# A change to a kernel

A Trainium2 kernel in Tile. Each change is traced through the code before it is run; then its result is given, and at the end why.

## The inputs

From the reference program:

~~~python
kernel_name = 'mk_adj_preln_d2_adj_512_3d8471'
def setup_inputs(seed: int = 0):
    np.random.seed(seed)
    _w = jnp.asarray
    def _rec_inputs():
        import jax
        import jax.numpy as jnp
        _gk = jax.random.key(seed)
        x = -0.0003929 + 0.9999 * jax.random.normal(jax.random.fold_in(_gk, 1), (64, 256, 512), jnp.float32)
        _a = jax.random.bernoulli(jax.random.fold_in(_gk, 2), 0.0625, (256, 256))
        _a = jnp.logical_or(_a, jnp.swapaxes(_a, -1, -2))
        _a = jnp.logical_or(_a, jnp.eye(256, dtype=bool))
        _af = _a.astype(jnp.float32)
        _af = _af * jax.random.uniform(jax.random.fold_in(_gk, 3), (256, 256), jnp.float32, 0.05, 1)
        adj = _af
        return x, adj
    x, adj = _rec_inputs()
    def _L0_gnn_setup():
        import jax, jax.numpy as jnp
        import numpy as np
        B, N, D, O = (8, 4096, 512, 512)
        key = jax.random.key(seed)
        k1, k2, k3, k4 = jax.random.split(key, 4)
        x = jax.random.normal(k1, (B, N, D), dtype=jnp.float32)
        adj = jax.random.uniform(k2, (N, N), dtype=jnp.float32)
        weight = jax.random.normal(k3, (D, O), dtype=jnp.float32) * 0.02
        bias = jax.random.normal(k4, (O,), dtype=jnp.float32) * 0.02
        return {'x': x, 'adj': adj, 'weight': weight, 'bias': bias}
    _L0_gnn_all = _L0_gnn_setup()
    _L0_gnn_in = {k: v for k, v in _L0_gnn_all.items() if k in ('weight', 'bias', )}
    del _L0_gnn_all
    def _L1_gnn_setup():
        import jax, jax.numpy as jnp
        import numpy as np
        B, N, D, H = (4, 2048, 512, 8)
        HD = D // H
        key = jax.random.key(seed)
        ks = jax.random.split(key, 10)
        x = jax.random.normal(ks[0], (B, N, D), dtype=jnp.float32)
        adj = (jax.random.uniform(ks[1], (N, N)) < 0.1).astype(jnp.float32)
        s = 1.0 / np.sqrt(D)
        Wq = jax.random.normal(ks[2], (D, D), dtype=jnp.float32) * s
        Wk = jax.random.normal(ks[3], (D, D), dtype=jnp.float32) * s
        Wv = jax.random.normal(ks[4], (D, D), dtype=jnp.float32) * s
        Wo = jax.random.normal(ks[5], (D, D), dtype=jnp.float32) * s
        bq = jnp.zeros((D,), jnp.float32)
        bk = jnp.zeros((D,), jnp.float32)
        bv = jnp.zeros((D,), jnp.float32)
        bo = jnp.zeros((D,), jnp.float32)
        return {'x': x, 'adj': adj, 'Wq': Wq, 'bq': bq, 'Wk': Wk, 'bk': bk, 'Wv': Wv, 'bv': bv, 'Wo': Wo, 'bo': bo}
    _L1_gnn_all = _L1_gnn_setup()
    _L1_gnn_in = {k: v for k, v in _L1_gnn_all.items() if k in ('Wq', 'bq', 'Wk', 'bk', 'Wv', 'bv', 'Wo', 'bo', )}
    del _L1_gnn_all
    return {
        "x": x,
        "adj": adj,
        "L0_gnn_weight": _L0_gnn_in["weight"],
        "L0_gnn_bias": _L0_gnn_in["bias"],
        "L1_gnn_Wq": _L1_gnn_in["Wq"],
        "L1_gnn_bq": _L1_gnn_in["bq"],
        "L1_gnn_Wk": _L1_gnn_in["Wk"],
        "L1_gnn_bk": _L1_gnn_in["bk"],
        "L1_gnn_Wv": _L1_gnn_in["Wv"],
        "L1_gnn_bv": _L1_gnn_in["bv"],
        "L1_gnn_Wo": _L1_gnn_in["Wo"],
        "L1_gnn_bo": _L1_gnn_in["bo"],
    }
~~~

## The kernel

This version passes the check below. Parts that the changes do not touch are left out, as marked.

~~~python
from contextlib import ExitStack
import concourse.bass as bass
import concourse.tile as tile
from concourse import mybir
from concourse.masks import make_identity
from concourse._compat import with_exitstack
F32 = mybir.dt.float32
I32 = mybir.dt.int32
AF = mybir.ActivationFunctionType
ALU = mybir.AluOpType
AX = mybir.AxisListType
P = 128
# ... lines 13 to 41 left out
def general_path(tc, x, adj, w0, b0, wq, bq, wk, bk, wv, bv, wo, bo, out):
    nc = tc.nc
    B, N, D = x.shape
    H, HD = 8, D // 8
    DC, NT, HP = D // P, N // P, H // 2
    with ExitStack() as ctx:
# ... lines 48 to 50 left out
        small = ctx.enter_context(tc.tile_pool(name="g_small", bufs=2))
        psum = ctx.enter_context(tc.tile_pool(name="g_psum", bufs=1, space=bass.MemoryType.PSUM))
# ... lines 53 to 69 left out
        pa = psum.tile([P, NT, N], F32, tag="mm", name="g_pa", bufs=2)
# ... lines 71 to 78 left out
        def body(i):
            xt = act.tile([P, NT, D], F32, name="g_xt")
# ... lines 81 to 86 left out
            for t in range(NT):
                nc.scalar.activation(h[:, t, :], xt[:, t, :], AF.Relu, bias=nb[:, t:t + 1], scale=rs[:, t:t + 1])
            nc.gpsimd.tensor_tensor(xt, xt, b0_r[:, None, :].to_broadcast([P, NT, D]), op=ALU.add)
            yT = act.tile([P, DC, N], F32, name="g_yT")
            for d in range(DC):
                ps = psum.tile([P, N], F32, tag="mm", name=f"g_py{d}", bufs=2)
# ... lines 93 to 95 left out
                nc.scalar.copy(yT[:, d, :], ps)
            x1 = act.tile([P, NT, D], F32, name="g_x1")
            mv = small.tile([P, NT, 2], F32, name="g_mv1")
            for t in range(NT):
                ps = psum.tile([P, D], F32, tag="mm", name=f"g_pw{t}", bufs=2)
                for d in range(DC):
                    nc.tensor.matmul(ps, yT[:, d, t * P:(t + 1) * P], w0_sb[:, d, :],
                                     start=(d == 0), stop=(d == DC - 1))
                nc.vector.tensor_tensor(x1[:, t, :], ps, xt[:, t, :], op=ALU.add)
                moments(nc, small, mv, t, x1[:, t, :], "g1")
            rs, nb = norm_scales(nc, small, mhalf, mv, "g1")
            h1T = act.tile([P, DC, N], F32, name="g_h1T")
            for t in range(NT):
                h1 = act.tile([P, D], F32, name="g_h1")
                nc.scalar.activation(h1, x1[:, t, :], AF.Relu, bias=nb[:, t:t + 1], scale=rs[:, t:t + 1])
                ps = psum.tile([P, DC, P], F32, tag="mm", name=f"g_ph{t}", bufs=2)
                for d in range(DC):
                    nc.tensor.transpose(ps[:, d, :], h1[:, d * P:(d + 1) * P], ident)
                nc.vector.tensor_copy(h1T[:, :, t * P:(t + 1) * P], ps)
            nc.gpsimd.tensor_tensor(x1, x1, bo_r[:, None, :].to_broadcast([P, NT, D]), op=ALU.add)
            qk = []
            for w, bias, n in ((wq_sb, bq_c, "q"), (wk_sb, bk_c, "k")):
                o = act.tile([P, HP, N], F32, name=f"g_{n}T")
                for m in range(HP):
                    ps = psum.tile([P, N], F32, tag="mm", name=f"g_p{n}{m}", bufs=2)
                    for d in range(DC):
                        nc.tensor.matmul(ps, w[:, d, m * P:(m + 1) * P], h1T[:, d, :],
                                         start=(d == 0), stop=(d == DC - 1))
                    nc.scalar.activation(o[:, m, :], ps, AF.Identity, bias=bias[:, m:m + 1])
                qk.append(o)
            v = act.tile([P, NT, D], F32, name="g_v")
            for t in range(NT):
                ps = psum.tile([P, D], F32, tag="mm", name=f"g_pv{t}", bufs=2)
                for d in range(DC):
                    nc.tensor.matmul(ps, h1T[:, d, t * P:(t + 1) * P], wv_sb[:, d, :],
                                     start=(d == 0), stop=(d == DC - 1))
                nc.vector.tensor_tensor(v[:, t, :], ps, bv_r, op=ALU.add)
            oT = act.tile([P, HP, N], F32, name="g_oT")
            for hp in range(HP):
# ... lines 135 to 141 left out
                nc.vector.scalar_tensor_tensor(a.rearrange("p (j t) m -> p j (t m)", j=2), ps, SCALE, mask_b,
                                               op0=ALU.mult, op1=ALU.add)
                nmax = small.tile([P, 2 * NT], F32, name="g_nmax")
                nc.vector.tensor_reduce(nmax, a, AX.X, ALU.max, negate=True)
                den = small.tile([P, 2 * NT], F32, name="g_den")
                for i4 in range(2 * NT):
                    nc.scalar.activation(a[:, i4, :], a[:, i4, :], AF.Exp, bias=nmax[:, i4:i4 + 1],
                                         accum_out=den[:, i4:i4 + 1])
                rden = small.tile([P, 2 * NT], F32, name="g_rden")
                nc.vector.reciprocal(rden, den)
                for i4 in range(2 * NT):
                    nc.gpsimd.tensor_scalar(a[:, i4, :], a[:, i4, :], rden[:, i4:i4 + 1], None, op0=ALU.mult)
                po = psum.tile([P, N], F32, tag="po", name=f"g_po{hp}")
                aT = att.tile([P, 2, NT, N], F32, tag="aT", name=f"g_aT{hp}")
                for j in range(2):
                    ps = psum.tile([P, NT, N], F32, tag="mm", name=f"g_tr{hp}{j}", bufs=2)
# ... lines 158 to 161 left out
                    nc.scalar.copy(aT[:, j], ps)
# ... lines 163 to 166 left out
            for t in range(NT):
                ps = psum.tile([P, D], F32, tag="mm", name=f"g_pp{t}", bufs=2)
# ... lines 169 to 171 left out
                nc.vector.tensor_tensor(x1[:, t, :], ps, x1[:, t, :], op=ALU.add)
# ... lines 173 to 192 left out
):
    nc = tc.nc
    B, N, D = x.shape
    H, HD = 8, D // 8
    DC = D // P
    NT = N // P
    GB = 2
    T = GB * NT
    GN = GB * N
    NG = B // GB
    HQ = 2
    HF = D // 2
    assert (N, D, HD, GN) == (256, 512, 64, 512)
    keep = ctx.enter_context(tc.tile_pool(name="keep", bufs=1))
    stats = keep.tile([P, 2, NG * HQ], F32, name="stats")
# ... lines 208 to 211 left out
    xpool = main.enter_context(tc.tile_pool(name="x", bufs=4))
    act = main.enter_context(tc.tile_pool(name="act", bufs=1))
    tmp = main.enter_context(tc.tile_pool(name="tmp", bufs=3))
    small = main.enter_context(tc.tile_pool(name="small", bufs=4))
    psum = main.enter_context(tc.tile_pool(name="psum", bufs=1, space=bass.MemoryType.PSUM))
    main.enter_context(tc.manual_schedule())
    free_banks, bank_of = list(range(8)), {}
    def bank(shape, name):
        i = free_banks.pop(0)
        t = psum.tile(shape, F32, tag=f"bank{i}", name=name)
        bank_of[id(t)] = (i, t)
        return t
    def give(t):
        free_banks.append(bank_of.pop(id(t))[0])
    clock, later, entered = [0], [], [0]
    def after(delay, fn, *args):
        entered[0] += 1
        later.append((clock[0] + delay, entered[0], fn, args))
    def tick():
# ... lines 231 to 233 left out
        for _, _, fn, args in due:
            fn(*args)
    X, H0, Q, K, V, OT = {}, {}, {}, {}, {}, {}
# ... lines 237 to 239 left out
    def blocks_of(xt, i, k):
        return xt[32 * i:32 * i + 32, k * NT:(k + 1) * NT, :]
    def load(g):
        X[g] = xpool.tile([P, T, D], F32, tag="x", name=f"x_{g}")
        for k in range(GB):
            for i in range(NI):
                nc.sync.dma_start(blocks_of(X[g], i, k), by_block(x[g * GB + k], i))
    def quarter(xt, i, k):
        return xt[:, k * NT:(k + 1) * NT, i * HF:(i + 1) * HF]
    X1 = [dram.tile([GB, N, D], F32, name=f"residual_{g}") for g in range(NG)]
    HT = [dram.tile([P, DC, NI, GB, N // NI], F32, name=f"hidden_{g}") for g in range(NG)]
    load(0)
    adj_r = tmp.tile([P, NT, N], F32, tag="u", name="adj_r")
# ... lines 253 to 263 left out
    def turn_adjacency():
        adj_p = tmp.tile([P, NT, N], F32, tag="u", name="adj_p")
# ... lines 266 to 268 left out
        pa = bank([P, NT, N], "pa")
        for t in range(NT):
            for u in range(NT):
                nc.tensor.transpose(pa[:, t, u * P:(u + 1) * P],
                                    adj_p[:, u, t * P:(t + 1) * P], ident)
        nc.vector.tensor_copy(adjT, pa)
        give(pa)
# ... lines 276 to 278 left out
    top_b = top[:, None, :].to_broadcast([P, 2 * NT, N])
    def masks():
        adj_sb = tmp.tile([P, NT, N], F32, tag="u", name="adj_sb")
        nc.sync.dma_start(adj_sb, adj.rearrange("(t p) m -> p t m", p=P))
        yield
        pm = bank([P, NT, N], "pm")
# ... lines 285 to 287 left out
        nc.vector.tensor_scalar(maskT, pm, -1.0, 1.0, op0=ALU.mult, op1=ALU.add)
        give(pm)
        yield
        nc.vector.tensor_scalar(maskT, maskT, MASKED, None, op0=ALU.mult)
        yield
        nc.vector.tensor_scalar(adj_sb, adj_sb, -1.0, 1.0, op0=ALU.mult, op1=ALU.add)
        yield
        nc.vector.tensor_scalar(adj_sb, adj_sb, MASKED, None, op0=ALU.mult)
        yield
        rowmax = small.tile([P, NT], F32, tag="rowmax", name="rowmax", bufs=1)
        nc.vector.tensor_reduce(rowmax, adj_sb, AX.X, ALU.max)
        spread = tmp.tile([P, NT, P], F32, tag="u", name="spread")
        nc.vector.tensor_copy(spread, rowmax[:, :, None].to_broadcast([P, NT, P]))
        yield
        pt = bank([P, N], "pt")
        for t in range(NT):
            nc.tensor.transpose(pt[:, t * P:(t + 1) * P], spread[:, t, :], ident)
        nc.vector.tensor_copy(top, pt)
        give(pt)
    L1 = {}
    def load_layer1(n):
        w, bias = {"q": (wq, bq), "k": (wk, bk), "v": (wv, bv), "o": (wo, bo)}[n]
        if n in "qk":
            L1[n] = load_weight(nc, const, w, f"w{n}_sb"), load_column(nc, const, bias, f"b{n}_c")
        elif n == "v":
            L1[n] = load_weight(nc, const, w, "wv_sb"), None
        else:
            bv_c = const.tile([P, DC], F32, name="bv_c")
            wo_sb = const.tile([P, DC, D], F32, name="wo_sb")
# ... lines 317 to 322 left out
            L1[n] = wo_sb, load_row(nc.sync, const, bias, "bo_r"), bv_c
    def out_bias():
        wo_sb, bo_r, bv_c = L1["o"]
        bvb = tmp.tile([P, DC, P], F32, tag="u", name="bvb")
        nc.vector.tensor_copy(bvb, bv_c[:, :, None].to_broadcast([P, DC, P]))
        yield
        ps = bank([P, D], "pbo")
        for d in range(DC):
            nc.tensor.matmul(ps, bvb[:, d, :], wo_sb[:, d, :], start=(d == 0), stop=(d == DC - 1))
        nc.vector.tensor_tensor(bo_r, ps, bo_r, op=ALU.add)
        give(ps)
    W = {}
    def weight_sums(eng, w, n, spread=None):
        def part(i, j):
            return w[:, 2 * j:2 * j + 2, i * HF:(i + 1) * HF]
        s = {m: const.tile([P, 2, HF], F32, name=f"w{n}_{m}") for m in ("s1", "s2", "s4")}
        ops = ((s["s1"], part(1, 0), part(1, 1), ALU.add), (s["s2"], s["s1"], part(0, 0), ALU.subtract),
               (part(1, 0), part(0, 0), part(1, 0), ALU.subtract), (s["s4"], part(0, 1), s["s2"], ALU.subtract))
        for i, (o, p, q, op) in enumerate(ops):
            todo = lambda o=o, p=p, q=q, op=op: eng.tensor_tensor(o, p, q, op=op)
            if spread is None:
                todo()
            else:
                after(spread[i], todo)
        W[n] = dict(s, a11=part(0, 0), a12=part(0, 1), a22=part(1, 1), s3=part(1, 0))
    class Halves:
        def __init__(self, name, tokens, which):
            self.tokens = tokens
            self.t = {n: act.tile([P, 2, N], F32, tag=f"{n}{which}", name=f"{n}_{name}")
                      for n in ("t1", "t2", "t3", "t4")}
        def operand(self, n, c=slice(0, 2)):
            if n[0] == "t":
                return self.t[n][:, c, :]
            j, k = int(n[1]) - 1, int(n[2]) - 1
            return self.tokens[k][:, 2 * j:2 * j + 2, :][:, c, :]
        def sums(self, eng, which=("t1", "t2", "t3", "t4"), c=slice(0, 2)):
            args = {"t1": ("b12", "b11"), "t2": ("b22", "t1"), "t3": ("b22", "b12"), "t4": ("b21", "t2")}
            for n in which:
                p, q = args[n]
                eng.tensor_tensor(self.t[n][:, c, :], self.operand(p, c), self.operand(q, c), op=ALU.subtract)
    def product(ps, s, a, halves, b, by_token, start=True, stop=True):
        for m in range(2):
            for c in range(2):
                w, y = s[a][:, c, :], halves.operand(b, c)
# ... lines 367 to 413 stand in the diff
        for a in ONCE:
# ... lines 415 to 424 stand in the diff
        def __init__(self, x, t):
            self.x, self.t = x, t
        def operand(self, n):
            if n[0] == "t":
                return self.t[..., {"t1": 0, "t3": 1, "t2": 2, "t4": 3}[n], :]
            return self.x[..., int(n[1]) - 1, int(n[2]) - 1, :]
        def sums(self, eng):
            t, op = self.t, ALU.subtract
# ... lines 433 to 503 stand in the diff
        n = T // batches
        h = []
        def scales(i):
            h.append(norm_scales(nc, small, mhalf, mv[:, i * n:(i + 1) * n, :], f"0_{g}_{i}"))
            if i == 0:
                H0[g] = act.tile([P, T, D], F32, tag="h", name=f"h_{g}", bufs=2)
        def relu(t):
            rs, nb = h[t // n]
            nc.scalar.activation(H0[g][:, t, :], xt[:, t, :], AF.Relu,
                                 bias=nb[:, t % n:t % n + 1], scale=rs[:, t % n:t % n + 1])
        def bias(t):
            nc.gpsimd.tensor_tensor(xt[:, t, :], xt[:, t, :], b0_r, op=ALU.add)
        for t in range(T):
            after(moments_at[t], moments, nc, small, mv, t, xt[:, t, :], f"0_{g}")
            if (t + 1) % n == 0:
                after(scales_at[t // n], scales, t // n)
            after(relus_at[t], relu, t)
            after(biases_at[t], bias, t)
    def layer0(g):
        xt, h = X.pop(g), H0.pop(g)
        yT = act.tile([P, DC, GN], F32, tag=f"yT{g % 2}", name=f"yT_{g}")
        halves = Halves(f"y_{g}", [yT[:, :, k * N:(k + 1) * N] for k in range(GB)], g % 2 if g < NG - 1 else 0)
        pss = {}
        def adjacency(d, b):
            if d not in pss:
                pss[d] = bank([P, GN], f"py_{g}_{d}")
            for k in range(NT):
                nc.tensor.matmul(pss[d][:, b * N:(b + 1) * N], h[:, b * NT + k, d * P:(d + 1) * P],
                                 adjT[:, k, :], start=(k == 0), stop=(k == NT - 1))
        if g == 0:
            for d in range(DC):
                adjacency(d, 0)
        for d in range(DC):
            for b in range(1 if g == 0 else 0, GB):
                adjacency(d, b)
# ... lines 539 to 557 stand in the diff
                                     bias=nb[:, t:t + 1], scale=rs[:, t:t + 1])
        def turn(k):
            for t in range(NT):
                nc.vector.transpose(r[:, :, k, t, :], h1[:, k * NT + t, :].rearrange("p (j b) -> p j b", b=32))
        def leave_residual(k):
            for i in range(NI):
                nc.sync.dma_start(by_block(X1[g][k], i), blocks_of(xt, i, k))
        def leave_hidden():
# ... lines 566 to 574 stand in the diff
            if done.count(k) == 2:
                s = slice(k * NT, (k + 1) * NT)
                for t in range(k * NT, (k + 1) * NT):
                    nc.vector.bn_aggr(mv[:, t, :], st[t])
                rs, nb = norm_scales(nc, small, mhalf, mv[:, s, :], f"1_{g}_{k}")
                wait = 2 if g < NG - 1 else 3
                after(wait, relu, k, rs, nb)
                after(1 if len(done) < 4 else 2, leave_residual, k)
# ... lines 583 to 589 stand in the diff
        for k in range(GB):
            nc.sync.dma_start(H1T[g][:, k].rearrange("p d n -> p (d n)").rearrange("p (i n) -> p i n", n=N // NI),
                              HT[g][:, :, :, k, :].rearrange("p d i n -> p (d i) n"))
    def load_residual(g):
        X[g] = xpool.tile([P, T, D], F32, tag="x", name=f"x1_{g}")
# ... lines 595 to 663 stand in the diff
        for c in range(2):
            for b in range(GB):
                ps = [bank([P, NT * N], f"sc_{g}_{qd}_{c}{b}_{j}") for j in range(2)]
                q, k = Q[g][qd, b], K[g][qd, b]
                for kt in range(NT):
                    for j in range(2):
                        nc.tensor.matmul(ps[j][:, kt * N:(kt + 1) * N],
                                         k[j * HD:(j + 1) * HD, c, kt * P:(kt + 1) * P],
                                         q[j * HD:(j + 1) * HD, c, :], start=True, stop=True)
                a = A[c, b] = pair[c][:, b]
                for j in range(2):
# ... lines 675 to 685 stand in the diff
    def key_sum(g, qd, c, b):
        if c + b == 0:
            AS["all"] = act.tile([P, 2, GB, 2, N], F32, tag="h1", name=f"as_{g}_{qd}")
        AS[c, b] = AS["all"][:, c, b]
        a4 = A[c, b].rearrange("p (j k) n -> p j k n", j=2)
        nc.gpsimd.tensor_tensor(AS[c, b], a4[:, :, 0, :], a4[:, :, 1, :], op=ALU.add)
    def attend(g, qd):
        pd = bank([P, GN], f"pden_{g}_{qd}")
        po = [bank([P, GN], f"pav_{g}_{qd}_{f}") for f in range(2)]
        for b in range(GB):
            for h in range(4):
                nc.tensor.matmul(pd[h * 32:(h + 1) * 32, b * N:(b + 1) * N], ones[:, 0:32], AS[h // 2, b][:, h % 2, :],
                                 start=True, stop=True, tile_position=(0, h * 32))
        for b in range(GB):
            v = V[g][qd, b]
            for k in range(NT):
                for f in range(2):
                    for h in range(4):
                        nc.tensor.matmul(po[f][h * 32:(h + 1) * 32, b * N:(b + 1) * N],
                                         v[:, k, h * HD + f * 32:h * HD + f * 32 + 32],
# ... lines 706 to 713 stand in the diff
            nc.vector.reciprocal(rden[:, c * P:(c + 1) * P], den[:, c * P:(c + 1) * P])
        early = 2 if g >= FIRST2 and (g, qd) != (NG - 1, 1) else 4
        for c in range(early):
            invert(c)
# ... lines 718 to 738 stand in the diff
    side = [[] for _ in range(NG)]
    mask_steps, bias_steps = masks(), out_bias()
    STEPS = 11
    for i, n in enumerate("qkvo"):
        side[2 + 2 * i].append((load_layer1, n))
        side[4 + 4 * i].append((lambda n: weight_sums(nc.gpsimd, L1[n][0], n, [2 + STEPS * j for j in range(4)]), n))
    for i in range(2):
        side[13 + i].append((lambda: next(bias_steps, None),))
    for i in range(7):
        side[20 + i].append((lambda: next(mask_steps, None),))
# ... lines 749 to 757 left out
    for g in range(NG):
# ... lines 759 to 763 left out
        elif g + 2 < NG:
            ready(g + 2, (1, 4, 7, 8), (9,), (16, 17, 18, 19), (17, 17, 18, 19))
        if g == NG - 2:
            hidden_sums(0, 1, 2, 16, 16)
        steps = layer0(g)
        run(steps, 4)
        if g + 3 < NG:
            load(g + 3)
        if g == NG - 3:
            load_hidden(0)
        if g == NG - 1:
            load_hidden(1)
            break
        run(steps)
    run(queries_keys(0))
# ... lines 779 to 785 stand in the diff
        load_residual(g)
        if g + 2 < NG:
            load_hidden(g + 2)
# ... lines 789 to 806 stand in the diff
            tick()
            run(values(g + 1))
            if g + 2 < NG:
                hidden_sums(g + 2, 2, 3, 4, 5)
                if g + 2 >= FIRST2:
# ... lines 812 to 817 stand in the diff
    worst = small.tile([P, 1], F32, tag="worst", name="worst", bufs=1)
    nc.vector.tensor_scalar(bad, stats.rearrange("p s i -> p (s i)"), BOUND, None, op0=ALU.is_gt)
    nc.vector.tensor_reduce(worst, bad, AX.X, ALU.max)
    pf = bank([1, 1], "pf")
    nc.tensor.matmul(pf, worst, ones[:, 0:1], start=True, stop=True)
    nc.vector.tensor_copy(flag, pf)
    give(pf)
    run(last)
# ... lines 826 to 832 left out
def kernel(**inputs):
# ... lines 834 to 836 left out
    from concourse import mybir as _mybir
    from concourse.bass_utils import run_bass_kernel_spmd as _run
    nc = _bacc.Bacc("TRN2", target_bir_lowering=False, num_devices=1)
    arrays, args = {}, []
    for name in _INS:
        a = _np.ascontiguousarray(inputs[name])
        arrays[f"in_{name}_dram"] = a
        args.append(nc.dram_tensor(f"in_{name}_dram", a.shape, _mybir.dt.from_np(a.dtype), kind="ExternalInput").ap())
    for i, (shape, dtype) in enumerate(_OUTS):
        dt = _mybir.dt.from_np(_np.dtype(dtype))
        args.append(nc.dram_tensor(f"out_{i}_dram", shape, dt, kind="ExternalOutput").ap())
# ... lines 848 to 852 left out
~~~

## The check

Each version is built for the chip and then run in the instruction-level simulator with its race detector on. The run must end, and the outputs must be finite and agree with the reference within bounds. A version can fail by a data race, a semaphore race, a deadlock, NaN or inf, wrong values, a read of memory that it has not written, or a refusal by the build. The simulator fills memory that was never written with NaN and refuses most reads of bytes that still belong to an earlier tile. Tile gives a tile its slot at its first write; tiles of one tag take their slots in the order in which the code first writes them, while other ready work may be reordered; a deadlock over slots is found when the kernel is built.

## Change 1, to the kernel above

~~~diff
--- before.py
+++ after.py
@@ -367,47 +367,48 @@
                 lhs, rhs = (y[:, m * P:(m + 1) * P], w) if by_token else (w[:, m * P:(m + 1) * P], y)
                 nc.tensor.matmul(ps[:, m, :], lhs, rhs, start=(start and m + c == 0), stop=(c == 1),
                                  skip_group_check=True)
-    def project(s, halves, by_token, name, read, finish, first_half_first=False):
-        def new(n):
-            return bank([P, 2, N], f"{name}{n}")
-        pa = new("a")
+    def project(s, halves, by_token, name, place, first, done=None):
+        def put(ps, i, k):
+            first(place(i, k), ps, i)
+        def more(ps, i, k):
+            o = place(i, k)
+            add(o, ps, o)
+        def complete(i, k):
+            if done:
+                done(i, k)
+        pa = bank([P, 2, N], f"{name}a")
         product(pa, s, "a11", halves, "b11", by_token, stop=False)
-        u1 = read(pa, 1)
-        yield
-        if first_half_first:
-            pc = new("c")
-            product(pc, s, "s1", halves, "t1", by_token, stop=False)
-            c22 = read(pc, 0)
-            yield
-        pb = new("b")
+        put(pa, 0, 0)
+        yield
+        pc = bank([P, 2, N], f"{name}c")
+        product(pc, s, "s3", halves, "t3", by_token, stop=False)
+        put(pc, 1, 1)
+        yield
+        product(pa, s, "s2", halves, "t2", by_token, start=False, stop=False)
+        put(pa, 1, 0)
+        yield
+        pb = bank([P, 2, N], f"{name}b")
         product(pb, s, "a12", halves, "b21", by_token)
-        finish(pb, u1, 0, 0)
+        more(pb, 0, 0)
         give(pb)
-        yield
-        product(pa, s, "s2", halves, "t2", by_token, start=False, stop=False)
-        u2 = read(pa, 2)
-        yield
-        if not first_half_first:
-            pc = new("c")
-            product(pc, s, "s1", halves, "t1", by_token, stop=False)
-            c22 = read(pc, 0)
-            yield
-        product(pa, s, "s3", halves, "t3", by_token, start=False)
-        u3 = read(pa, 3)
-        finish(pa, c22, 1, 1)
+        complete(0, 0)
+        yield
+        product(pa, s, "s1", halves, "t1", by_token, start=False, stop=False)
+        more(pa, 1, 1)
+        complete(1, 1)
+        yield
+        product(pc, s, "a22", halves, "t4", by_token, start=False)
+        more(pc, 1, 0)
+        give(pc)
+        complete(1, 0)
+        yield
+        product(pa, s, "s4", halves, "b22", by_token, start=False)
+        put(pa, 0, 1)
         give(pa)
-        yield
-        pd = new("d")
-        product(pd, s, "a22", halves, "t4", by_token)
-        finish(pd, u3, 1, 0)
-        give(pd)
-        yield
-        product(pc, s, "s4", halves, "b22", by_token, start=False)
-        finish(pc, u2, 0, 1)
-        give(pc)
+        complete(0, 1)
         yield
     ONCE = {"a12": "b21", "a22": "t4", "s4": "b22"}
-    FIRST2 = 4
+    FIRST2 = 2
     W2, spare = {}, []
     def block_sums(n):
         todo = []
@@ -415,10 +416,10 @@
             w = W[n][a]
             def part(i, j):
                 return w[:, j, i * P:(i + 1) * P]
-            s1, s2, s3, s4 = (spare.pop(0) for _ in range(4))
-            W2[n, a] = dict(a11=part(0, 0), a12=part(0, 1), a22=part(1, 1), s1=s1, s2=s2, s3=s3, s4=s4)
+            s1, s2, s4 = (spare.pop(0) for _ in range(3))
+            W2[n, a] = dict(a11=part(0, 0), a12=part(0, 1), a22=part(1, 1), s1=s1, s2=s2, s3=part(1, 0), s4=s4)
             for o, p, q, op in ((s1, part(1, 0), part(1, 1), ALU.add), (s2, s1, part(0, 0), ALU.subtract),
-                                (s3, part(0, 0), part(1, 0), ALU.subtract), (s4, part(0, 1), s2, ALU.subtract)):
+                                (part(1, 0), part(0, 0), part(1, 0), ALU.subtract), (s4, part(0, 1), s2, ALU.subtract)):
                 todo.append((nc.gpsimd.tensor_tensor, o, p, q, op))
         return todo
     class Blocks:
@@ -433,71 +434,126 @@
             eng.tensor_tensor(t[..., 0:2, :], self.x[..., :, 1, :], self.x[..., 0, :, :], op=op)
             eng.tensor_tensor(t[..., 2, :], self.operand("b22"), t[..., 0, :], op=op)
             eng.tensor_tensor(t[..., 3, :], self.operand("b21"), t[..., 2, :], op=op)
-    def product2(own, shared, s, x, by_token, fresh):
-        q = own.rearrange("p m (n k) -> p (m n) k", k=P)
-        c11, c12, c21, c22 = (q[:, i, :] for i in ((0, 2, 1, 3) if by_token else (0, 1, 2, 3)))
-        for o, a, b, start in ((shared[:, 0, :], "a11", "b11", True), (shared[:, 1, :], "s2", "t2", False),
-                               (shared[:, 2, :], "s3", "t3", False),
-                               (c22 if fresh else shared[:, 3, :], "s1", "t1", fresh),
-                               (c11, "a12", "b21", False), (c12, "s4", "b22", False), (c21, "a22", "t4", False)):
-            lhs, rhs = s[a], x.operand(b)
-            if by_token:
-                lhs, rhs = rhs, lhs
-            nc.tensor.matmul(o, lhs, rhs, start=start, stop=True, skip_group_check=True)
-    def finish2(o, own, shared, u, by_token, fresh):
-        def quarters(t):
-            return t.rearrange("p m (n k) -> p (m n) k", k=P)
-        def spread(i, n):
-            return shared[:, i:i + 1, :].to_broadcast([P, n, P])
-        q = quarters(o)
-        lower = q[:, 1::2, :] if by_token else q[:, 2:4, :]
-        right = q[:, 2:4, :] if by_token else q[:, 1::2, :]
-        return [(o, own, u), (q, spread(0, 4), q), (q[:, 1:4, :], spread(1, 3), q[:, 1:4, :]),
-                (lower, spread(2, 2), lower),
-                (right[:, 0, :], quarters(own)[:, 3, :], right[:, 0, :]) if fresh else (right, spread(3, 2), right)]
-    def project2(n, halves, blocks, by_token, name, read, target):
+    def project2(n, halves, blocks, by_token, name, place, first, done=None, add_up=False):
         s = W[n]
-        def new(i):
-            return bank([P, 2, N], f"{name}{i}")
-        def once(own, a, i, k, u, fresh):
-            shared = bank([P, 4, P], f"{name}r")
-            product2(own, shared, W2[n, a], blocks[ONCE[a]], by_token, fresh)
-            return own, shared, finish2(target(i, k), own, shared, u, by_token, fresh)
-        def finish_all(*products):
-            for ops in zip(*(ops for _, _, ops in products)):
-                for op in ops:
-                    add(*op)
-            for own, shared, _ in products:
-                give(own)
-                give(shared)
-        pa = new("a")
+        def part(t, i, k):
+            m, h = (k, i) if by_token else (i, k)
+            t = t if m is None else t[:, m:m + 1, :]
+            return t.rearrange("p m (h j) -> p (m h) j", j=P) if h is None else t[:, :, h * P:(h + 1) * P]
+        class Inner:
+            def __init__(self, a, i, k, own, shared, fresh):
+                self.w, self.x, self.own = W2[n, a], blocks[ONCE[a]], own
+                self.sum, self.r, self.fresh = shared[:, 0:1, :], shared[:, 1:2, :], fresh
+                self.o = place(i, k)
+            def mm(self, o, a, b, start=False):
+                lhs, rhs = self.w[a], self.x.operand(b)
+                if by_token:
+                    lhs, rhs = rhs, lhs
+                nc.tensor.matmul(o[:, 0, :], lhs, rhs, start=start, stop=True, skip_group_check=True)
+            def add(self, src, i, k):
+                o = part(self.o, i, k)
+                add(o, src.to_broadcast([P, o.shape[1], P]), o)
+            def u1(self, start):
+                self.mm(self.sum, "a11", "b11", start)
+            def only(self, i, k):
+                self.mm(part(self.own, i, k), *{(0, 0): ("a12", "b21"), (0, 1): ("s4", "b22"), (1, 0): ("a22", "t4")}[i, k],
+                        start=self.fresh)
+                self.fresh = False
+            def u2(self):
+                self.mm(self.sum, "s2", "t2")
+            def s3t3(self, start=False):
+                self.mm(self.r, "s3", "t3", start)
+            def u3(self):
+                self.mm(self.sum, "s1", "t1")
+        def put(ps, i, k):
+            first(place(i, k), ps, i)
+        def more(ps, i, k):
+            o = place(i, k)
+            add(o, ps, o)
+        def complete(i, k):
+            if done:
+                done(i, k)
+        pa = bank([P, 2, N], f"{name}a")
         product(pa, s, "a11", halves, "b11", by_token, stop=False)
-        u1 = read(pa, 1)
-        yield
-        pc = new("c")
-        product(pc, s, "s1", halves, "t1", by_token, stop=False)
-        c22 = read(pc, 0)
+        put(pa, 0, 0)
+        yield
+        pc = bank([P, 2, N], f"{name}c")
+        product(pc, s, "s3", halves, "t3", by_token, stop=False)
+        put(pc, 1, 1)
         yield
         product(pa, s, "s2", halves, "t2", by_token, start=False, stop=False)
-        u2 = read(pa, 2)
-        yield
-        c12 = once(pc, "s4", 0, 1, u2, False)
-        yield
-        c11 = once(new("b"), "a12", 0, 0, u1, True)
-        finish_all(c12, c11)
-        yield
-        product(pa, s, "s3", halves, "t3", by_token, start=False)
-        u3 = read(pa, 3)
-        add(target(1, 1), pa, c22)
+        put(pa, 1, 0)
+        yield
+        pb, px = bank([P, 2, N], f"{name}b"), bank([P, 4, P], f"{name}x")
+        p2 = Inner("a12", 0, 0, pb, px[:, 0:2, :], True)
+        p4 = Inner("a22", 1, 0, pc, px[:, 2:4, :], False)
+        p2.u1(True)
+        p2.add(p2.sum, 0, 0)
+        for i, k in ((0, 0), (0, 1), (1, 0)):
+            p2.only(i, k)
+        p4.u1(False)
+        p4.add(p4.sum, 0, 0)
+        p4.only(0, 0)
+        yield
+        product(pa, s, "s1", halves, "t1", by_token, start=False, stop=False)
+        more(pa, 1, 1)
+        complete(1, 1)
+        yield
+        py = bank([P, 2, P], f"{name}y")
+        p3 = Inner("s4", 0, 1, pa, py, False)
+        def begin(src, i, k):
+            o = part(p3.o, i, k)
+            first(o, src, 0, None if by_token else i)
+        p3.u1(True)
+        if add_up:
+            p3.add(p3.sum, 0, 0)
+        else:
+            begin(p3.sum, 0, 0)
+            begin(part(pa, 1, 1), 1, 1)
+        p4.only(0, 1)
+        p4.only(1, 0)
+        for p in (p2, p4):
+            p.u2()
+            p.add(p.sum, 1, 0)
+            p.s3t3()
+            p.add(p.r, 1, None)
+        yield
+        p3.only(1, 0)
+        p3.only(0, 0)
+        p3.only(0, 1)
+        if not add_up:
+            begin(part(pa, 1, 0), 1, 0)
+            begin(part(pa, 0, 1), 0, 1)
+        p3.u2()
+        p3.add(p3.sum, 1, 0)
+        if add_up:
+            more(pa, 0, 1)
+        else:
+            p3.add(part(pa, 0, 0), 0, 0)
         give(pa)
-        yield
-        finish_all(once(new("d"), "a22", 1, 0, u3, True))
-        yield
-    def partial(name, n):
-        return tmp.tile([P, 2, N], F32, tag="u", name=f"u{n}_{name}")
+        for m, n in ((0, N), (1, P)) if add_up else ((slice(0, 3), P),):
+            o, u = (t if add_up else t.rearrange("p m (h j) -> p (m h) j", j=P) for t in (place(0, 0), pb))
+            add(o[:, m, 0:n], u[:, m, 0:n], o[:, m, 0:n])
+        give(pb)
+        more(pc, 1, 0)
+        give(pc)
+        for p in (p2, p4):
+            p.u3()
+            p.add(p.sum, None, 1)
+        give(px)
+        complete(0, 0)
+        complete(1, 0)
+        p3.s3t3()
+        p3.add(p3.r, 1, None)
+        p3.u3()
+        p3.add(p3.sum, None, 1)
+        give(py)
+        complete(0, 1)
+        yield
     def add(o, ps, u):
         nc.vector.tensor_tensor(o, ps, u, op=ALU.add)
-    RESIDUAL = {0: (1, 1), 1: (0, 0), 2: (0, 1), 3: (1, 0)}
+    def add_to(o, ps, i):
+        add(o, ps, o)
     def ready(g, moments_at, scales_at, relus_at, biases_at, batches=1):
         xt = X[g]
         mv = small.tile([P, T, 2], F32, tag="mv", name=f"mv0_{g}")
@@ -539,19 +595,15 @@
             ps = pss.pop(d)
             nc.scalar.copy(yT[:, d, :], ps)
             give(ps)
-            if d >= 2:
-                halves.sums(nc.gpsimd, ("t1", "t2"), d - 2)
+            halves.sums(nc.gpsimd, ("t1",) if d < 2 else ("t3", "t2"), d % 2)
             if d == 3:
-                halves.sums(nc.gpsimd, ("t3", "t4"))
+                halves.sums(nc.gpsimd, ("t4",))
             yield
         mv = small.tile([P, T, 2], F32, tag="mv", name=f"mv1_{g}")
         st = [small.tile([P, 2, nc.vector.BN_STATS_DIM], F32, tag="st1", name=f"st1_{g}_{t}", bufs=8) for t in range(T)]
         h1 = act.tile([P, T, D], F32, tag="h1", name=f"h1_{g}")
         r = act.tile([P, DC * NI, GB, NT, 32], F32, tag="r", name=f"r_{g}")
         done = []
-        def read(ps, n):
-            o = quarter(xt, *RESIDUAL[n])
-            add(o, ps, o)
         def relu(k, rs, nb):
             for t in range(NT):
                 nc.scalar.activation(h1[:, k * NT + t, :], xt[:, k * NT + t, :], AF.Relu,
@@ -566,9 +618,8 @@
             dst = HT[g].rearrange("(j f) d i k n -> i f d j (k n)", f=32)
             for i in range(NI):
                 nc.sync.dma_start(dst[i], r[32 * i:32 * i + 32].rearrange("p (d j) k t b -> p d j (k t b)", j=NI))
-        def finish(ps, u, i, k):
+        def finished(i, k):
             o = quarter(xt, i, k)
-            add(o, ps, o)
             for t in range(NT):
                 nc.vector.bn_stats(st[k * NT + t][:, i, :], o[:, t, :])
             done.append(k)
@@ -583,7 +634,7 @@
                 after(wait + 1, turn, k)
                 if len(done) == 4:
                     after(wait + 2, leave_hidden)
-        yield from project(W["0"], halves, True, f"w_{g}", read, finish)
+        yield from project(W["0"], halves, True, f"w_{g}", lambda i, k: quarter(xt, i, k), add_to, finished)
     H1T, HH, HO = {}, {}, {}
     def load_hidden(g):
         H1T[g] = xpool.tile([P, GB, DC, N], F32, tag="x", name=f"h1T_{g}")
@@ -595,69 +646,69 @@
         nc.sync.dma_start(X[g], X1[g].rearrange("k (t p) d -> p (k t) d", p=P))
     def hidden_sums(g, *steps):
         HH[g] = Halves(f"h_{g}", [H1T[g][:, k] for k in range(GB)], 0 if g else 1)
-        for step, n in zip(steps, ("t1", "t2", "t3", "t4")):
+        for step, n in zip(steps, ("t3", "t1", "t2", "t4")):
             after(step, HH[g].sums, nc.gpsimd, (n,))
-    H2 = {}
+    H2, O2 = {}, {}
     def block_hidden(g, step):
         t = act.tile([P, GB, 4, P], F32, tag="t2", name=f"t2_{g}")
         t4 = act.tile([P, 4, P], F32, tag="t24", name=f"t24_{g}")
         x = H1T[g][:, :, 2:4, :].rearrange("p k c (n j) -> p k c n j", j=P)
+        H2[g] = block_sums_of(x, t, HH[g], t4, nc.gpsimd, step)
+    def block_outputs(g, eng, step):
+        t4 = act.tile([P, 4, P], F32, tag="t24o", name=f"t24o_{g}")
+        x = OT[g][:, 2:4, :].rearrange("p c (k n j) -> p k c n j", k=GB, j=P)
+        O2[g] = block_sums_of(x, AS["rest"][:, 2:4, :].rearrange("p k (q j) -> p k q j", j=P), HO[g], t4, eng, step)
+    def block_sums_of(x, t, halves, t4, eng, step):
         both = Blocks(x, t)
-        last = Blocks(HH[g].t["t4"].rearrange("p c (n j) -> p c n j", j=P), t4)
-        H2[g] = {f"b2{k + 1}": Blocks(x[:, k], t[:, k]) for k in range(GB)}
-        H2[g]["t4"] = last
-        after(step, both.sums, nc.gpsimd)
-        after(step + 1, last.sums, nc.gpsimd)
+        last = Blocks(halves.t["t4"].rearrange("p c (n j) -> p c n j", j=P), t4)
+        after(step, both.sums, eng)
+        after(step + 1, last.sums, eng)
+        return {"b21": Blocks(x[:, 0], t[:, 0]), "b22": Blocks(x[:, 1], t[:, 1]), "t4": last}
     def queries_keys(g):
         for n, store in (("q", Q), ("k", K)):
             store[g] = {}
             bias = L1[n][1]
-            def read(ps, m):
-                u = partial(f"{n}_{g}", m)
-                for c in range(2):
-                    f = 2 * (m in (0, 3)) + c
-                    nc.scalar.activation(u[:, c, :], ps[:, c, :], AF.Identity, bias=bias[:, f:f + 1])
-                return u
-            def target(i, k):
-                o = store[g][i, k] = act.tile([P, 2, N], F32, tag=f"{n}{i}{k}", name=f"{n}_{g}_{i}{k}")
-                return o
-            def finish(ps, u, i, k):
-                add(target(i, k), ps, u)
+            def first(o, ps, i, m=None):
+                for c in range(2) if m is None else (m,):
+                    to, src = (o[:, c, :], ps[:, c, :]) if m is None else (o, ps)
+                    nc.scalar.activation(to, src, AF.Identity, bias=bias[:, 2 * i + c:2 * i + c + 1])
+            def place(i, k):
+                if (i, k) not in store[g]:
+                    store[g][i, k] = act.tile([P, 2, N], F32, tag=f"{n}{i}{k}", name=f"{n}_{g}_{i}{k}")
+                return store[g][i, k]
             if g < FIRST2:
-                yield from project(W[n], HH[g], False, f"{n}_{g}", read, finish)
+                yield from project(W[n], HH[g], False, f"{n}_{g}", place, first)
             else:
-                yield from project2(n, HH[g], H2[g], False, f"{n}_{g}", read, target)
+                yield from project2(n, HH[g], H2[g], False, f"{n}_{g}", place, first)
     def values(g):
         v = act.tile([P, HQ, GB, NT, HF], F32, tag="yT0", name=f"v_{g}")
         V[g] = {(i, k): v[:, i, k] for i in range(HQ) for k in range(GB)}
-        def read(ps, m):
-            u = partial(f"v_{g}", m)
-            nc.scalar.copy(u, ps)
-            return u
-        def finish(ps, u, i, k):
-            add(V[g][i, k], ps, u)
+        def first(o, ps, i, m=None):
+            nc.scalar.copy(o, ps)
+        def place(i, k):
+            return V[g][i, k]
         if g < FIRST2:
-            yield from project(W["v"], HH.pop(g), True, f"v_{g}", read, finish)
+            yield from project(W["v"], HH.pop(g), True, f"v_{g}", place, first)
         else:
-            yield from project2("v", HH.pop(g), H2.pop(g), True, f"v_{g}", read, lambda i, k: V[g][i, k])
+            yield from project2("v", HH.pop(g), H2.pop(g), True, f"v_{g}", place, first)
     def quarter_of(batch, i):
         return batch.rearrange("(t p) d -> p t d", p=P)[:, :, i * HF:(i + 1) * HF]
     def post(g):
         xt = X.pop(g)
         halves = HO.pop(g)
-        done = []
-        def read(ps, n):
-            o = quarter(xt, *RESIDUAL[n])
-            add(o, ps, o)
-        def finish(ps, u, i, k):
-            o = quarter(xt, i, k)
-            add(o, ps, o)
-            done.append(k)
+        def place(i, k):
+            return quarter(xt, i, k)
+        complete = []
+        def done(i, k):
+            complete.append(k)
             if g == NG - 1:
-                nc.sync.dma_start(quarter_of(out[g * GB + k], i), o)
-            elif done.count(k) == 2:
+                nc.sync.dma_start(quarter_of(out[g * GB + k], i), quarter(xt, i, k))
+            elif complete.count(k) == 2:
                 nc.sync.dma_start(out[g * GB + k].rearrange("(t p) d -> p t d", p=P), xt[:, k * NT:(k + 1) * NT, :])
-        yield from project(W["o"], halves, True, f"o_{g}", read, finish, first_half_first=True)
+        if g < FIRST2:
+            yield from project(W["o"], halves, True, f"o_{g}", place, add_to, done)
+        else:
+            yield from project2("o", halves, O2.pop(g), True, f"o_{g}", place, add_to, done, add_up=True)
     A, AS = {}, {}
     def score(g, qd, sum_delay):
         pair = [act.tile([P, GB, 2 * NT, N], F32, tag="h", name=f"a_{g}_{qd}_{c}", bufs=2) for c in range(2)]
@@ -675,11 +726,11 @@
                     nc.vector.scalar_tensor_tensor(a[:, j * NT:(j + 1) * NT, :].rearrange("p k n -> p (k n)"),
                                                    ps[j], SCALE, maskT_f, op0=ALU.mult, op1=ALU.add)
                     give(ps[j])
-                if g == NG - 1 and c + b == 2:
+                if (g, qd) == (NG - 1, 1) and c + b == 2:
                     after(2, lambda a: nc.vector.tensor_tensor(a, a, top_b, op=ALU.subtract), a)
                 else:
                     nc.gpsimd.tensor_tensor(a, a, top_b, op=ALU.subtract)
-                after(3 + 2 * c + b, exponent, a)
+                after((3, 4, 5, 8)[2 * c + b], exponent, a)
                 after(sum_delay + 2 * c + b, key_sum, g, qd, c, b)
     def exponent(a):
         nc.scalar.activation(a, a, AF.Exp)
@@ -706,8 +757,9 @@
                                          A[h // 2, b][:, (h % 2) * NT + k, :],
                                          start=(k == 0), stop=(k == NT - 1), tile_position=(0, h * 32))
         i = g * HQ + qd
-        dens = act.tile([P, 2, GN], F32, tag="yT1", name=f"den_{g}_{qd}")
-        den, rden = dens[:, 0, :], dens[:, 1, :]
+        if i == 0:
+            AS["rest"] = act.tile([P, 4, GN], F32, tag="yT1", name="rest")
+        den, rden = AS["rest"][:, 0, :], AS["rest"][:, 1, :]
         nc.scalar.activation(den, pd, AF.Identity, accum_out=stats[:, 0, i:i + 1])
         give(pd)
         def invert(c):
@@ -718,21 +770,31 @@
         if qd == 0:
             OT[g] = act.tile([P, DC, GN], F32, tag="r", name=f"oT_{g}")
             HO[g] = Halves(f"o_{g}", [OT[g][:, :, k * N:(k + 1) * N] for k in range(GB)], 1)
+        def note():
+            nc.scalar.activation(den, rden, AF.Identity, accum_out=stats[:, 1, i:i + 1])
         def divide():
             for c in range(early, 4):
                 invert(c)
             for f in range(2):
                 nc.vector.tensor_tensor(OT[g][:, 2 * qd + f, :], po[f], rden, op=ALU.mult)
                 give(po[f])
-            nc.scalar.activation(den, rden, AF.Identity, accum_out=stats[:, 1, i:i + 1])
-            if g < NG - 2 or qd == 0:
-                HO[g].sums(nc.gpsimd if g < NG - 1 else nc.vector, ("t1",) if qd == 0 else ("t2", "t3", "t4"))
-            elif g == NG - 2:
-                after(9, HO[g].sums, nc.gpsimd, ("t2", "t3", "t4"))
+            if g < NG - 1:
+                after(3, note)
             else:
-                HO[g].sums(nc.vector, ("t2",))
-                after(1, HO[g].sums, nc.vector, ("t3", "t4"))
-        after(1 if g < NG - 1 or qd else 8, divide)
+                note()
+            eng = nc.gpsimd if g < NG - 1 else nc.vector
+            wait = 5 if g == NG - 2 else 0
+            sums = lambda: HO[g].sums(eng, ("t3", "t2", "t4"))
+            if qd == 0:
+                HO[g].sums(eng, ("t1",))
+            else:
+                if wait:
+                    after(wait, sums)
+                else:
+                    sums()
+                if g >= FIRST2:
+                    block_outputs(g, eng, wait + 2)
+        after(1 if g < NG - 1 or qd else 3, divide)
     def run(gen, steps=99):
         for _ in zip(range(steps), gen):
             tick()
@@ -779,7 +841,7 @@
     score(0, 0, 12)
     tick()
     run(steps)
-    hidden_sums(1, 1, 2, 8, 9)
+    hidden_sums(1, 1, 2, 6, 7)
     run(values(0))
     for g in range(NG):
         attend(g, 0)
@@ -789,18 +851,19 @@
         score(g, 1, 5)
         tick()
         for t in range(T):
-            after(9 + t, lambda t, xt: nc.gpsimd.tensor_tensor(xt[:, t, :], xt[:, t, :], L1["o"][1], op=ALU.add), t, X[g])
+            after((9 if g < NG - 1 else 4) + t, lambda t, xt: nc.gpsimd.tensor_tensor(xt[:, t, :], xt[:, t, :], L1["o"][1], op=ALU.add), t, X[g])
         if g == 0:
             for n, tag in ((4 * DC, "w0_sb"), (4, "w0_s1"), (4, "w0_s2"), (4, "w0_s4"), (4, "adjT"), (4, "b0_r")):
                 t = const.tile([P, n, P], F32, tag=tag, name=f"spare_{tag}")
                 spare.extend(t[:, i, :] for i in range(n))
-        if g < 3:
-            for i, work in enumerate(block_sums("qkv"[g])):
-                after(4 + i // 2, *work)
+        for n, at in (("q", 7),) if g == 0 else (("k", 1), ("v", 5)) if g == 1 else (("o", 2),) if g == 2 else ():
+            for i, work in enumerate(block_sums(n)):
+                after(at + i // 3, *work)
         if g + 1 < NG:
             run(queries_keys(g + 1))
         else:
-            run(post(g - 1))
+            last = post(g - 1)
+            run(last, 5)
         attend(g, 1)
         if g + 1 < NG:
             score(g + 1, 0, 5)
@@ -812,6 +875,7 @@
                     block_hidden(g + 2, 6)
                 run(post(g))
     tick()
+    run(last)
     last = post(NG - 1)
     run(last, 4)
     bad = tmp.tile([P, 2 * NG * HQ], F32, tag="u", name="bad")
~~~

### Trace

1. Hunks in order.
 - `project` is re-sequenced: banks a, c, b; partial sums go straight to `place(i, k)`; `FIRST2` goes from 4 to 2.
 - `block_sums` takes three spares instead of four, with s3 in place in `part(1, 0)`.
 - `product2`/`finish2` become class `Inner`; `project2` uses banks a, c, b, x, y and gains `add_up`.
 - `layer0` changes the order of t1..t4 and uses `finished` with `add_to`.
 - `block_outputs` is new: tag "t24o" (2 KiB) and `AS["rest"][:, 2:4, :]`.
 - `queries_keys`, `values` and `post` take `place`/`first`/`done`; `post` uses `project2` from g = 2.
 - `score` alters delays. `attend` keeps one "rest" tile in tag "yT1", delays `note`, and moves the `divide` delay for (NG-1, 0) from 8 to 3.
 - The main loop alters the `block_sums` times and runs `post(g - 1)` for only 5 steps before `attend(g, 1)`, finishing it after.

2. Is the algebra of `project` right? pa = P1 goes to (0,0). pc = s3·t3 goes to (1,1). pa + s2·t2 = U2 goes to (1,0). a12·b21 is added to (0,0): C11. pa + s1·t1 is added to (1,1): U2+P5+P7 = C22. pc + a22·t4 is added to (1,0): U2+P7+P4 = C21. pa + s4·b22 is put to (0,1): U2+P5+P3 = C12. All four are right. Only `start and m + c == 0` clears the bank's written-bits, so columns m = 1 overwrite first and add later.

3. Are the t halves written before use in `layer0`? d = 0, 1 give t1 chunks 0, 1 from b12 and b11. d = 2, 3 give t3 and t2 from b22, with `c = d % 2`. t4 follows at d = 3. Every operand precedes its reader.

4. Does in-place s3 in `block_sums` spoil whole-block users? It overwrites a quarter of a12, a22 and s4, which of `project` and `project2` only `project` reads whole. For q at g = 0 the delay is 7: `queries_keys(1)` issues q's s4 product before its seventh yield, and the following `tick()` is the seventh. k at g = 1 comes after `queries_keys(1)`; v after `values(1)`; o at g = 2 after `post(1)`. Spares: 16+4+4+4+4+4 = 36, and 4 weights × 3 blocks × 3 = 36, so `spare.pop(0)` never runs dry.

5. Can `note` at +3 read a later `rden`? After `attend(g, 0)` there are one tick and fourteen ticks of `queries_keys`; after `attend(g, 1)`, one tick and seven of `values`. Divide +1 and note +3 give tick 4, ahead of the next writer. The "rest" slices 2:4 are disjoint from den and rden.

6. Space: one new tag of 2048 bytes in a nearly full SBUF. The printed tiles come to about 90112 (act) + 32768 (x) + 6144 (tmp) + roughly 82300 (const, stats), leaving about 1.5 KiB of about 208 KiB for `small`. Several tile lines are left out, so the total cannot be closed; no refusal follows from it.

7. Now the last iteration, g = 31 (NG = 64/2 = 32). What does `divide` for (31, 0) write, and when? `OT[g] = act.tile([P, DC, GN], F32, tag="r", ...)` comes from a pool with bufs=1, so OT[31] shares the single "r" slot with OT[30]. Its first write is `nc.vector.tensor_tensor(OT[g][:, 2 * qd + f, :], po[f], rden, ...)`. Likewise `Halves(..., 1)` puts HO[31].t1 in tag "t11" with HO[30].t1.

8. Ticks after `attend(31, 0)`: `score(31, 1, 5)`, then `tick()` is tick 1; `last = post(30)`; `run(last, 5)` gives ticks 2 to 6. In the old text the delay of 8 fell on tick 8, directly after post's seventh step. With 3, `divide` is issued after post(30)'s second step (pa = a11·b11, pc = s3·t3).

9. Who still reads OT[30] then? `halves.tokens` are slices of OT[30], and `O2[30]` views `OT[g][:, 2:4, :]`. Step 4 of `project2` reads it in `p2.u1`, `p2.only` (b21); step 6 reads b22 in `p3.u1(True)`; step 7 reads it in `p3.only`. HO[30].t1 is read in step 5, `product(pa, s, "s1", halves, "t1", ...)`. All come after the write of OT[31] in the code. So OT[31] cannot get the slot until post(30)'s readers end.

10. Does anything in post(30) wait on that `divide`? Under `manual_schedule()`, with the written order kept, the VectorE multiply stands ahead of step 3's `put(pa, 1, 0)`. The Trainium skill's page on TensorE and PSUM states that ScalarE/VectorE queues are strict FIFO. Step 5's matmul into pa must follow that read, so PE never gets there and OT[30] is never released: a cycle.

11. Does the cycle close if ready VectorE work could pass the blocked multiply? Banks decide. At `attend(31, 0)` pd and po0, po1 leave the list; pd returns, so six are free; score rotates them. Post takes pa, pc: four free, f1..f4. `divide` appends po0, po1. Step 4 takes f1, f2 for pb, px. `attend(31, 1)` takes f3 as pd and f4, po0 as its po, then returns f3: the list is [po1, f3]. Its own `divide` appends f4 and po0 at the next tick. Step 6's `py = bank(...)` therefore takes po1's bank. That tag's slot is freed only after the (31, 0) multiply reads po[1], which waits for OT[30], whose b22 reader `p3.u1` writes py. The cycle closes here as well.

12. `project2`'s remaining algebra: with `add_up`, quarter sums come from px and py, and `more(pa, 0, 1)` adds the rest of (0, 1). `begin` for q/k/v writes all four sub-blocks before the adds. The only(i, k) start flag is true once, on pb; pc and pa continue with bits set. No earlier fault appears.

13. Weighed: the tight SBUF total is open but unproven. The slot cycle on tag "r" (with "t11" and po1's bank beside it) follows from printed lines under either ordering and would be met when the kernel is built. The forecast is a deadlock.

Verdict before the run: it deadlocks (chance of passing: 7 in 100).

### Result

The version deadlocked.

~~~text
DeadlockException: Deadlock detected!
Tile oT_31_21283 (needed by I-21345, InstTensorTensor from kernel.py::779) is waiting for a slot of tag 'r' of pool 'act' (bufs=1); all of that tag's slots are held by oT_30_20861.
Tile as_31_1_21366 (needed by I-21367, InstTensorTensor from kernel.py::742) is waiting for a slot of tag 'h1' of pool 'act' (bufs=1); all of that tag's slots are held by as_31_0_21187.
If the tiles on a line above must be live at the same time, raise bufs= for their tag or give some of them another tag.
  line 912, in kernel: with _tile.TileContext(nc) as tc:
~~~

## Trying a fix

The message's first line is steps 7 to 10: oT_31 waits for oT_30 on tag 'r', and HO[31].t1 would wait likewise on "t11". Its second line is another slip. `score(31, 1, 5)` sets key sums for ticks 5 to 8 and exponents for 3, 4, 5, 8, but `run(last, 5)` leaves six ticks before `attend(31, 1)`. That call still reads as_31_0 for c = 1, so as_31_0 stays held while as_31_1 waits, and PE needs both. The A of c = b = 1 lacks its exponent too. A `divide` past tick 6 would leave two free banks where `attend` pops three. So OT[31] needs a slot dead by then ("x", 8 KiB), its halves tags t10 to t40, and `score` delays ending at 6.

~~~diff
--- before.py
+++ after.py
@@ -731,5 +731,5 @@
                 else:
                     nc.gpsimd.tensor_tensor(a, a, top_b, op=ALU.subtract)
-                after((3, 4, 5, 8)[2 * c + b], exponent, a)
+                after(((2, 3, 4, 5) if (g, qd) == (NG - 1, 1) else (3, 4, 5, 8))[2 * c + b], exponent, a)
                 after(sum_delay + 2 * c + b, key_sum, g, qd, c, b)
     def exponent(a):
@@ -769,6 +769,7 @@
             invert(c)
         if qd == 0:
-            OT[g] = act.tile([P, DC, GN], F32, tag="r", name=f"oT_{g}")
-            HO[g] = Halves(f"o_{g}", [OT[g][:, :, k * N:(k + 1) * N] for k in range(GB)], 1)
+            pool, tag = (act, "r") if g < NG - 1 else (xpool, "x")
+            OT[g] = pool.tile([P, DC, GN], F32, tag=tag, name=f"oT_{g}")
+            HO[g] = Halves(f"o_{g}", [OT[g][:, :, k * N:(k + 1) * N] for k in range(GB)], 1 if g < NG - 1 else 0)
         def note():
             nc.scalar.activation(den, rden, AF.Identity, accum_out=stats[:, 1, i:i + 1])
@@ -849,5 +850,5 @@
         if g + 2 < NG:
             load_hidden(g + 2)
-        score(g, 1, 5)
+        score(g, 1, 5 if g < NG - 1 else 3)
         tick()
         for t in range(T):
~~~

OT[31] and its t1 no longer wait for post(30): x1_30 and x1_31 hold two of four "x" slots, and HH[31] is spent after `values(31)`. Exponents fall on ticks 2 to 5, key sums on 3 to 6, so `attend(31, 1)` reads finished tiles. No tag or byte is added. Block sums of O2[31] fall on ticks 9 and 10, after post(30)'s last reads. Unproven remain SBUF space and numeric bounds; a pass is likelier than not. Chance of passing: 76 in 100.

The patched version passed the check.

The pass confirms the three edits together; none was run alone, and the patched version was not run on a chip. It cures both faults, the slot cycle and the key sums that came too late, and keeps `run(last, 5)` and the divide on tick 3. It gives up the shared "r" slot for OT[31] and the later exponents and key sums of (31, 1). A shorter delay for `divide` would not undo the "r" cycle, because the multiply would still stand ahead of the readers of OT[30] in `post(30)`. Only a delay past tick 6 meets the shortage of banks that the try names.

## Why change 1 failed

The first rule comes from the code and from Tile: a tag with one slot gives it to the next tile only after the last use of the tile before, so under `manual_schedule()` a first write must not stand ahead, on its engine, of work which that use waits for. Before the change the delay of 8 fell after the seventh and last step of `post(30)`.

The second fault is one of written order. `attend` reads whatever `AS[c, b]` and `A[c, b]` hold when it is called, so every delayed `key_sum` and `exponent` has to fall at or before the last tick in front of that call. The kernel before the change ran `post(30)` to its end there: one tick and seven steps, and the last key sum fell on tick 8. With `run(last, 5)` two of the four key sums came after the call. Moving OT[31] alone would have left that fault in place.

On a chip. The build stops while the instructions are being ordered, so no program exists and nothing reaches a chip.

The trace in hindsight. Steps 7 to 10 decided the first fault, and they hold: the shared "r" slot, the divide on tick 3 after post's second step, the remaining readers of OT[30], and the VectorE order. Step 10 leaned on the meaning of `manual_schedule()`, which is not printed; step 11's bank count recounts correctly. The tick counts, in the trace and in the try, rest on the body of `tick`, which is left out. The patched version takes HO[31] off tag "t11", which step 7 named. Step 6's doubt is settled: the patched version keeps tag "t24o" and builds.

The trace missed the second fault. Step 8 counted the six ticks before `attend(31, 1)` but did not set them against the key sums due on ticks 5 to 8 and the exponent due on 8, and step 12's "No earlier fault appears" looked only at the algebra of `project2`. Step 5's "fourteen ticks of `queries_keys`" does not apply to g = 31, where `note` runs inside `divide`.

To carry over. When a change moves a delayed callback earlier or splits a consumer loop around it, find each tile whose first write the callback makes, and check that no reader of the tile holding that tag's only slot waits for that write or for work queued behind it. A reader written before the callback's tick is safe in this respect, unless it, or work that it waits for, needs a slot that only work written later frees. Then recount the ticks left before each later call, and check that every delayed writer of what it reads still falls within them.
